# A change to a kernel

A Trainium2 kernel in Tile for eight cores. Each change is traced through the code before it is run; then its result is given, and at the end why.

## The inputs

From the reference program:

~~~python
kernel_name = 'mk_seq_postln_d1_jaxref_r8_65ff3b'
~~~

The reference program's inputs, by name, type and shape, before any split over the cores:

~~~text
L0_attn_hidden_states: bfloat16 [2, 1024, 128]
L0_attn_Wq: bfloat16 [128, 128]
L0_attn_bq: bfloat16 [128]
L0_attn_Wk: bfloat16 [128, 128]
L0_attn_bk: bfloat16 [128]
L0_attn_Wv: bfloat16 [128, 128]
L0_attn_bv: bfloat16 [128]
L0_ffn_ln1_g: bfloat16 [128]
L0_ffn_ln1_b: bfloat16 [128]
L0_ffn_ln2_g: bfloat16 [128]
L0_ffn_ln2_b: bfloat16 [128]
L0_ffn_wq: bfloat16 [128, 128]
L0_ffn_bq: bfloat16 [128]
L0_ffn_wk: bfloat16 [128, 128]
L0_ffn_bk: bfloat16 [128]
L0_ffn_wv: bfloat16 [128, 128]
L0_ffn_bv: bfloat16 [128]
L0_ffn_wo: bfloat16 [128, 128]
L0_ffn_bo: bfloat16 [128]
L0_ffn_gate_w: bfloat16 [128, 8]
L0_ffn_gate_b: bfloat16 [8]
L0_ffn_w1: bfloat16 [8, 128, 512]
L0_ffn_b1: bfloat16 [8, 512]
L0_ffn_w2: bfloat16 [8, 512, 128]
L0_ffn_b2: bfloat16 [8, 128]
~~~

## The kernel

This version passes the check below. Parts that the changes do not touch are left out, as marked.

~~~python
import contextlib
import math
import concourse.bass as bass
from concourse import mybir
BF = mybir.dt.bfloat16
F16 = mybir.dt.float16
F32 = mybir.dt.float32
I32 = mybir.dt.int32
U32 = mybir.dt.uint32
ACT = mybir.ActivationFunctionType
OP = mybir.AluOpType
AX = mybir.AxisListType
ENG = mybir.EngineType
EPS = 1e-5
# ... lines 15 to 22 stand in the diff
    return {"L0_attn_hidden_states": ("core_a", None, None)}
def redo_with_row_max(tc, ins, out, w, j4, b4):
    nc = tc.nc
    ident, colb, xg = w["ident"], w["colb"], w["xg"]
    with (
        tc.sbuf_pool(name="r_const", bufs=1) as cp,
        tc.sbuf_pool(name="r_work", bufs=2) as wp,
        tc.psum_pool(name="r_S", bufs=1) as psS,
        tc.psum_pool(name="r_T", bufs=1) as psT,
        tc.psum_pool(name="r_M", bufs=2) as psM,
    ):
        f32 = lambda shape, name: cp.tile(shape, F32, name="r_" + name)
        tmp = lambda shape, name: wp.tile(shape, F32, tag=name, name="r_" + name)
# ... lines 36 to 58 left out
        io = lambda t, pat, base: nc.gpsimd.iota(
            t, pattern=pat, base=base, channel_multiplier=0, allow_small_or_imprecise_dtypes=True
# ... lines 61 to 65 left out
        for t in (row, key):
            c = tmp([128, 8, 16], "edge")
            nc.vector.tensor_scalar(c[:], t[:], -1.0, 15.0, op0=OP.mult, op1=OP.add)
            nc.vector.tensor_tensor(out=t[:], in0=t[:], in1=c[:], op=OP.mult)
        nc.vector.tensor_tensor(out=dist[:], in0=dist[:], in1=dist[:], op=OP.mult)
        nc.vector.tensor_scalar(dist[:], dist[:], 1.5, None, op0=OP.is_gt)
        nc.vector.tensor_tensor(out=dist[:], in0=dist[:], in1=row[:], op=OP.mult)
        nc.vector.tensor_tensor(out=dist[:], in0=dist[:], in1=key[:], op=OP.mult)
        nc.vector.tensor_scalar(dist[:], dist[:], 0.5, -1e30, op0=OP.is_gt, op1=OP.mult)
# ... lines 75 to 77 left out
        pt = psT.tile([128, 2048], BF, tag="t", name="r_t")
        for c in range(8):
            nc.tensor.transpose(pt[:, c * 128 : c * 128 + 128], xg[:, c, :], ident[:])
        nc.vector.tensor_copy(
            XT[:].rearrange("k (p c) -> k c p", c=8), pt[:, 0:1024].rearrange("k (c p) -> k c p", p=128)
        )
        pt = psT.tile([128, 2048], BF, tag="t", name="r_t")
        for i in range(3):
            nc.tensor.transpose(pt[:, i * 128 : i * 128 + 128], w["wqkv"][:, i, :], ident[:])
        nc.vector.tensor_copy(WT[:].rearrange("k i f -> k (i f)"), pt[:, 0:384])
        def queries(t, wq, bias, src):
# ... lines 89 to 91 left out
            nc.vector.tensor_scalar(q[:], p[:, 0:128], bias, None, op0=OP.add)
            for h in range(16):
                nc.vector.tensor_scalar(Qm[:, t, h, :], q[:], hm[:, h : h + 1], None, op0=OP.mult)
        def attend(t, mask):
            o = tmp([128, 128], "o")
            for h in range(16):
# ... lines 98 to 102 left out
                if mask is None:
                    nc.vector.tensor_scalar(sm[:], s[:], SCALE, None, op0=OP.mult)
                else:
                    nc.vector.tensor_scalar(sm[:], s[:], SCALE, None, op0=OP.mult)
                    nc.vector.tensor_tensor(
                        out=sm[:].rearrange("p (b k) -> p b k", k=64), in0=sm[:].rearrange("p (b k) -> p b k", k=64),
                        in1=mask.unsqueeze(2).broadcast_to([128, 16, 64]), op=OP.add,
                    )
                mx = tmp([128, 1], "mx")
                nc.vector.tensor_reduce(out=mx[:], in_=sm[:], op=OP.max, axis=AX.X)
                nc.vector.tensor_scalar(mx[:], mx[:], -1.0, None, op0=OP.mult)
                p = tmp([128, 1024], "p")
                total = tmp([128, 1], "total")
                nc.scalar.activation(p[:], sm[:], ACT.Exp, bias=mx[:])
                nc.vector.tensor_reduce(out=total[:], in_=p[:], op=OP.add, axis=AX.X)
                ptr = psT.tile([128, 1024], F32, tag="t", name="r_tf")
# ... lines 119 to 130 left out
                nc.vector.tensor_scalar(o[:, h * 8 : h * 8 + 8], po[:, 0:8], rec[:], None, op0=OP.mult)
            return o
        def normalise(dst, y):
            st, mv, rs = tmp([128, 6], "st"), tmp([128, 2], "mv"), tmp([128, 1], "rs")
            nc.vector.bn_stats(st[:], y)
            nc.vector.bn_aggr(mv[:], st[:])
            nc.scalar.activation(rs[:], mv[:, 1:2], ACT.Ln, bias=eps[:])
            nc.scalar.activation(rs[:], rs[:], ACT.Exp, scale=-0.5)
            nc.vector.tensor_scalar(dst, y, mv[:, 0:1], rs[:], op0=OP.subtract, op1=OP.mult)
# ... lines 140 to 147 left out
        nc.vector.tensor_tensor(
            out=y[:], in0=res[:], in1=w["bvb"][:].unsqueeze(1).broadcast_to([128, 2, 128]), op=OP.add
        )
        x1 = f32([128, 2, 128], "x1")
        x2t = f32([128, 2, 128], "x2t")
        for t in range(2):
            queries(t, WT[:, 0, :], vcol(0), XT[:, bass.ds(j4 * 256 + t * 128, 128)])
        for i in range(2):
# ... lines 156 to 158 left out
            nc.vector.tensor_scalar(KT[:, sl], p[:], vcol(1), None, op0=OP.add)
# ... lines 160 to 165 left out
        for t in range(2):
            o = attend(t, mask[:, t, :])
            nc.vector.tensor_tensor(out=y[:, t, :], in0=y[:, t, :], in1=o[:], op=OP.add)
# ... lines 169 to 172 left out
            nc.vector.tensor_scalar(
                mine[:, t * 128 : t * 128 + 128], p[:, 0:128], vcol(2), vcol(3), op0=OP.mult, op1=OP.add
            )
        with tc.collective(
            replica_groups=[list(range(8))], shared_outs=[every[:], fin_all[:]], sems=2
        ) as cc:
# ... lines 179 to 184 left out
            for i in range(2):
# ... lines 186 to 188 left out
                nc.vector.tensor_scalar(KT[:, sl], p[:], vcol(5), None, op0=OP.add)
# ... lines 190 to 194 left out
            nc.vector.tensor_copy(bvc[:], vec[:, 8:9].broadcast_to([128, 128]))
# ... lines 196 to 198 left out
            nc.vector.tensor_tensor(out=bo2[:], in0=p[:, 0:128], in1=w["bob"][:], op=OP.add)
            vtf, B1C, b2f = f32([32, 128], "vtf"), f32([128, 32], "B1C"), f32([8, 128], "b2f")
            nc.vector.tensor_copy(vtf[:], w["vt"][:])
            nc.vector.tensor_copy(b2f[:], w["b2s"][:])
# ... lines 203 to 205 left out
            for t in range(2):
# ... lines 207 to 212 left out
                xt = x2t[:, t, :]
                nc.vector.tensor_tensor(out=xt, in0=p[:, 0:128], in1=bo2[:], op=OP.add)
                nc.vector.tensor_tensor(out=xt, in0=xt, in1=x1[:, t, :], op=OP.add)
# ... lines 216 to 219 left out
                nc.vector.tensor_scalar(h2[:], p[:, 0:128], vcol(6), vcol(7), op0=OP.mult, op1=OP.add)
                p = mm()
                nc.tensor.matmul(p[:, 0:8], h2[:], gwf[:], start=True, stop=True)
                lg, mx, oh = tmp([128, 8], "lg"), tmp([128, 8], "mx8"), tmp([128, 8], "oh")
                ix = wp.tile([128, 8], U32, tag="ix", name="r_ix")
                nc.vector.tensor_tensor(out=lg[:], in0=p[:, 0:8], in1=w["gb"][:], op=OP.add)
                nc.vector.max(mx[:], lg[:])
                nc.vector.max_index(ix[:], mx[:], lg[:])
                nc.vector.tensor_tensor(
                    out=oh[:], in0=w["iota"][:], in1=ix[:, 0:1].broadcast_to([128, 8]), op=OP.is_equal
                )
                p = transposed_rows = mm()
                nc.tensor.transpose(p[0:8, 0:128], oh[:], idf[:])
# ... lines 233 to 235 left out
                nc.tensor.matmul(p[:, 0:128], ohT[:], b2f[:], start=True, stop=True)
                acc = tmp([128, 128], "acc")
                nc.vector.tensor_tensor(out=acc[:], in0=p[:, 0:128], in1=xt, op=OP.add)
                nc.vector.tensor_tensor(out=acc[:], in0=acc[:], in1=x1[:, t, :], op=OP.add)
                for e in range(8):
# ... lines 241 to 252 left out
                    nc.vector.scalar_tensor_tensor(
                        out=acc[:], in0=p[:, 0:128], scalar=oh[:, e : e + 1], in1=acc[:], op0=OP.mult, op1=OP.add
                    )
                normalise(fin[:, t * 128 : t * 128 + 128], acc[:])
# ... lines 257 to 272 left out
def main_pass(tc, ins, out, cp):
# ... lines 274 to 277 left out
    AD = F16
    with (
        tc.sbuf_pool(name="work", bufs=2) as wp,
# ... lines 281 to 284 left out
    ):
# ... lines 286 to 298 left out
        nc.gpsimd.affine_select(
            out=ident[:], in_=ident[:], compare_op=OP.is_equal, fill=0.0, base=0,
            pattern=[[-1, 128]], channel_multiplier=1,
# ... lines 302 to 310 left out
        nc.gpsimd.affine_select(
            out=hm[:], in_=hm[:], compare_op=OP.is_ge, fill=0.0, base=0,
            pattern=[[-8, 16]], channel_multiplier=1,
        )
        nc.gpsimd.affine_select(
            out=hm[:], in_=hm[:], compare_op=OP.is_ge, fill=0.0, base=7,
            pattern=[[8, 16]], channel_multiplier=-1,
        )
        nc.gpsimd.dma_start(out=colb[:, 0:1], in_=A("bq")[:].unsqueeze(1))
        warm = cp.tile([128, 512], BF, name="warm")
        nc.vector.memset(warm[:], 0.0)
        pid = nc.partition_id()
        pw = psS.tile([128, 1024], F32, tag="S", name="pw")
        def keep_pe(k, tile=pw, n=512):
            for _ in range(k):
                nc.tensor.matmul(tile[:, 0:n], warm[:, 0:128], warm[:, 0:n], start=True, stop=True)
# ... lines 327 to 332 left out
        nc.sync.dma_start(out=bvb[:], in_=A("bv")[:].unsqueeze(0).broadcast_to([128, 128]))
        nc.sync.dma_start(out=xb[0:64, 1, :], in_=x2[bass.ds(j4 * 192 + 256, 64), :])
        for g, base in enumerate((0, 960, 64, 896)):
            nc.sync.dma_start(
                out=xb[64 + 16 * g : 80 + 16 * g, 1, :],
                in_=x2[base : base + 64, :].rearrange("(p c) f -> p c f", c=4)[:, bass.ds(j4, 1), :],
# ... lines 339 to 351 left out
        nc.sync.dma_start(out=bob[:], in_=Fn("bo")[:].unsqueeze(0).broadcast_to([128, 128]))
# ... lines 353 to 356 left out
        gb = cp.tile([128, 8], BF, name="gb")
        nc.sync.dma_start(out=gb[:], in_=Fn("gate_b")[:].unsqueeze(0).broadcast_to([128, 8]))
        b2s = cp.tile([8, 128], BF, name="b2s")
        nc.sync.dma_start(out=b2s[:], in_=Fn("b2")[:, :])
# ... lines 361 to 364 left out
        def load_experts():
            nc.vector.tensor_copy(w1s[:, 0, 0:1], mine[1][:, 0:1])
            nc.sync.dma_start(out=w1s[:], in_=Fn("w1").rearrange("e h f -> h e f"))
        def load_experts2():
            nc.vector.tensor_copy(w2s[:, 0, 0:1], every[0][:, 0, 0:1])
            nc.sync.dma_start(out=w2s[:], in_=Fn("w2").rearrange("e (c f) h -> f (e c) h", f=128))
# ... lines 371 to 378 left out
        nc.vector.tensor_reduce(out=hm4[:], in_=hm[:].rearrange("p (r a) -> p a r", a=4), op=OP.add, axis=AX.X)
        nc.vector.tensor_copy(HM4[:], hm4[:].unsqueeze(2).broadcast_to([128, 4, 128]))
        VEC = cp.tile([128, 9], F32, name="VEC")
        nc.gpsimd.tensor_copy(VEC[:, 0:1], colb[:, 0:1])
        nc.gpsimd.tensor_tensor(out=bqm[:], in0=hm4[:], in1=colb[:, 0:1].broadcast_to([128, 4]), op=OP.mult)
        HM = cp.tile([128, 16, 128], AD, name="HM")
        for h in (8, 12, 0, 4):
            nc.gpsimd.tensor_copy(HM[:, h : h + 4, :], hm[:, h : h + 4].unsqueeze(2).broadcast_to([128, 4, 128]))
# ... lines 387 to 390 left out
        iota = cp.tile([128, 8], U32, name="iota")
        nc.gpsimd.iota(iota[:], pattern=[[1, 8]], base=0, channel_multiplier=0)
# ... lines 393 to 410 left out
        pts = [
            psO.tile([128, 1024], BF, tag="O", name="pt0"),
            psO.tile([128, 1024], BF, tag="O", name="pt1"),
# ... lines 414 to 439 left out
        def mask_heads(dst, q, h0, h1):
            nc.vector.tensor_tensor(
                out=dst[:, h0:h1, :], in0=q.unsqueeze(1).broadcast_to([128, h1 - h0, 128]), in1=HM[:, h0:h1, :],
                op=OP.mult,
# ... lines 444 to 448 left out
        pqa = psO.tile([128, 512], F32, tag="O", name="pqa")
# ... lines 450 to 452 left out
        pkw = psO.tile([128, 512], F32, tag="O", name="pkw")
# ... lines 454 to 460 left out
        nc.vector.scalar_tensor_tensor(
            out=Qm4[:, 2:4, :], in0=pq[:, 0:128].unsqueeze(1).broadcast_to([128, 2, 128]), scalar=bq1,
            in1=HM4[:, 2:4, :], op0=OP.add, op1=OP.mult,
        )
        nc.scalar.copy(KW[:], pkw[:, 0:320])
        nc.vector.tensor_scalar(Qs[:, 0:192], pq[:, 0:192], bq1, None, op0=OP.add)
# ... lines 467 to 491 left out
        def qB():
# ... lines 493 to 498 left out
            nc.vector.tensor_scalar(Qs[:, 192:256], pq[:, 0:64], bq1, None, op0=OP.add)
# ... lines 500 to 509 left out
        def resid():
            nc.gpsimd.tensor_tensor(
                out=xbv[:], in0=xb[:], in1=bvb[:].unsqueeze(1).broadcast_to([128, 2, 128]), op=OP.add
# ... lines 513 to 516 left out
        def safe_count():
            cl = wp.tile([128, 4, 16], F32, tag="cl", name="cl")
            nc.vector.tensor_scalar(cl[:], chk[:], SUM_LO, SUM_HI, op0=OP.max, op1=OP.min)
            nc.vector.tensor_tensor(out=cl[:], in0=cl[:], in1=chk[:], op=OP.is_equal)
            with nc.allow_low_precision("a count up to 64"):
                nc.vector.tensor_reduce(out=fin[0][:, 128:129], in_=cl[:], op=OP.add, axis=AX.XY)
        def all_safe():
            pc = psM.tile([128, 512], F32, tag="m", name="pc")
            nc.tensor.matmul(pc[0:1, 0:8], ones[:], fin_all[0][:, :, 128], start=True, stop=True)
            tot = cp.tile([1, 1], F32, name="tot")
            nc.vector.tensor_reduce(out=tot[:], in_=pc[0:1, 0:8], op=OP.add, axis=AX.X)
            bad = cp.tile([1, 1], I32, name="bad")
            nc.vector.tensor_scalar(bad[:], tot[:], GOOD, None, op0=OP.not_equal)
            return nc.values_load(bad[:], min_val=0, max_val=1, skip_runtime_bounds_check_because="a comparison result")
        with tc.collective(
            replica_groups=[list(range(8))],
            shared_outs=[every[0][:], every[1][:], fin_all[0][:], fin_all[1][:]],
            sems=4,
        ) as cc:
            class Job:
                def __init__(self, pair, KQ, O, V, shift, fix, tot, sset):
                    self.pair, self.KQ, self.O, self.V = pair, KQ, O, V
                    self.shift, self.fix, self.tot, self.sset = shift, fix, tot, sset
                def S(self):
                    self.s = psS.tile([128, 1024], F32, tag="S", name="S")
                    self.pieces, calls = [], []
                    for k, unit in enumerate(self.pair):
                        off = 512 * k
                        for i, (vc, q0, nq, hs) in enumerate(unit):
                            n = len(hs) * nq
                            calls.append((i, k, vc, q0, nq, hs, off, n))
                            self.pieces.append((off, nq, vc, q0, hs))
                            off += n
                        self.width = off
                    for (i, k, vc, q0, nq, hs, off, n) in sorted(calls):
                        nc.tensor.matmul(
                            self.s[:, off : off + n], *self.KQ(vc, hs, q0, nq), start=True, stop=True,
                        )
                def E(self):
                    self.p = pp.tile([128, 1024], BF, tag="P", name="P")
                    w = self.width
                    nc.scalar.activation(self.p[:, 0:w], self.s[:, 0:w], ACT.Exp, bias=self.shift, scale=SCALE)
                def F(self):
                    return any([self.fix(self.p, off, nq, vc, hs) for (off, nq, vc, q0, hs) in self.pieces])
                def PV(self):
                    O, sset = self.O(), self.sset
                    for (off, nq, vc, q0, hs) in self.pieces:
                        if len(hs) == 16:
                            assert sset
                            for r in range(4):
                                nc.tensor.matmul(
                                    O[:, 16 + 4 * r : 20 + 4 * r, :], self.p[:, off + r * 128 : off + r * 128 + 128],
                                    V1[:, vc, 4 * r : 4 * r + 4, :], start=False, stop=(vc == 6), skip_group_check=True,
                                )
                            continue
                        for a, h in enumerate(hs):
                            n = sset.get(h, 0) + nq
                            first = not sset
                            sset[h] = n
                            nc.tensor.matmul(
                                O[q0 : q0 + nq, h, :], self.p[:, off + a * nq : off + (a + 1) * nq], self.V(vc, h),
                                start=first, stop=(n == self.tot), skip_group_check=True,
                            )
            def s1_jobs(t):
                u = []
                hsr = [list(range(4 * r, 4 * r + 4)) for r in range(4)]
                if t == 0:
                    for c in (0, 8, 9):
# ... lines 585 to 595 stand in the diff
                if vc == 8:
                    nc.gpsimd.memset(v[0:64, :, 64:128], 0.0)
                elif vc == 9:
                    nc.gpsimd.memset(v[64:128, :, 0:64], 0.0)
                return vc >= 8
            def fixB(P, off, nq, vc, hs):
                if vc == 7:
                    v = P[:, off : off + 256].rearrange("p (h q) -> p h q", h=4)
                    nc.gpsimd.memset(v[:, :, 32:48], 0.0)
                return vc == 7
            nofix = lambda *a: False
            def rstd(var, name, scale=None, act=False):
                rs = wp.tile([128, 1], F32, tag="rs" + name, name="rs")
                if act:
                    nc.scalar.activation(rs[:], var, ACT.Ln, bias=epst[:])
                    nc.scalar.activation(rs[:], rs[:], ACT.Exp, scale=-0.5)
                    return rs
                ve = wp.tile([128, 1], F32, tag="ve" + name, name="ve")
                if scale is None:
                    nc.vector.tensor_scalar(ve[:], var, EPS, None, op0=OP.add)
                else:
                    nc.vector.tensor_scalar(ve[:], var, scale, EPS * EPS, op0=OP.mult, op1=OP.add)
                nc.gpsimd.tensor_tensor(out=rs[:], in0=ve[:], in1=mhalf[:], op=OP.pow)
                return rs
            def stats(y):
                st = wp.tile([128, 6], F32, tag="st", name="st")
                nc.vector.bn_stats(st[:], y)
                mv = wp.tile([128, 2], F32, tag="mv", name="mv")
                nc.vector.bn_aggr(mv[:], st[:])
                return mv[:, 0:1], mv[:, 1:2]
            def normed(O, k, dst):
                rec = wp.tile([128, 16], F32, tag="rec", name="rec")
                nc.vector.reciprocal(rec[:], O[:, 0:16, 8])
                nc.vector.tensor_tensor(
                    out=dst.rearrange("p (h d) -> p h d", d=8), in0=O[:, 0:16, 0:8],
                    in1=rec[:].unsqueeze(2).broadcast_to([128, 16, 8]), op=OP.mult,
                )
                nc.vector.tensor_copy(chk[:, k, :], O[:, 0:16, 8])
            og = cp.tile([128, 16, 9], F32, name="og")
            def take_diag():
                nc.vector.tensor_copy(og[:], OT["1", 1][:, 16:32, :])
            def add_diag():
                for a in range(4):
                    nc.tensor.matmul(
                        OT["1", 1][64:96, a:16:4, :], identf[:, 32 * a : 32 * a + 32],
                        og[:].rearrange("p (r a) d -> p r a d", a=4)[:, :, a, :], start=False, stop=False,
                        skip_group_check=True,
# ... lines 643 to 646 left out
            class Fin1:
                def __init__(self, t):
                    self.t = t
                def a(self, O):
                    t = self.t
                    self.y = y = wp.tile([128, 128], F32, tag="y", name="y")
                    normed(O, t, y[:])
                    nc.vector.tensor_tensor(out=y[:], in0=y[:], in1=xbv[:, t, :], op=OP.add)
                    self.m, self.v = stats(y[:])
                    rs = rstd(self.v, "a", 1.0 + EPS)
                    self.z = wp.tile([128, 128], AD, tag="z", name="z")
                    nc.vector.tensor_scalar(self.z[:], y[:], self.m, rs[:], op0=OP.subtract, op1=OP.mult)
                def b(self):
                    t = self.t
                    pz = psM.tile([128, 1024], AD, tag="m", name="pz")
                    nc.tensor.transpose(pz[:, 0:128], self.z[:], ident16[:])
                    nc.vector.tensor_scalar(mine[t][:], pz[:, 0:128], g1, b1l, op0=OP.mult, op1=OP.add)
                    inc = cc.remote_dma_broadcast_einops(
                        every[t][:], mine[t][:], remote_sem=cc.sems[t], repeat="R p f -> S p R f"
                    )
                    cc.wait_inc(cc.sems[t], inc, acquire=[every[t][:]])
                def c(self):
                    t = self.t
                    pq = psM.tile([128, 512], F32, tag="m", name="pq2")
                    nc.tensor.matmul(pq[:, 0:128], w2x[:, 0, :], mine[t][:], start=True, stop=True)
                    q2 = wp.tile([128, 128], AD, tag="q2", name="q2")
                    nc.vector.tensor_scalar(q2[:], pq[:, 0:128], bq2, None, op0=OP.add)
                    mask_heads(Q2m[:, t], q2[:], 0, 8)
                    mask_heads(Q2m[:, t], q2[:], 8, 16)
                def x1(self):
                    rs1 = rstd(self.v, "b")
                    nc.vector.tensor_scalar(
                        x1[:, self.t, :], self.y[:], self.m, rs1[:], op0=OP.subtract, op1=OP.mult
                    )
                def d(self):
                    t = self.t
                    pk = psM.tile([128, 512], F32, tag="m", name="pk3")
                    nc.tensor.matmul(pk[:], w2x[:, 1, :], every[t][:, bass.ds(b4, 4), :], start=True, stop=True)
                    nc.vector.tensor_copy(K2T[:, t, 0:128], pk[:, 0:128])
                    nc.vector.tensor_copy(K2T[:, t, 128:512], pk[:, 128:512])
# ... lines 687 to 690 left out
                        nc.tensor.matmul(
                            pv[:, s * 128 : s * 128 + 128], every[t][:, bass.ds(b4 + s, 1), :], w2x[:, 2, :],
                            start=True, stop=True,
                        )
                    nc.vector.tensor_copy(V2[:, 4 * t : 4 * t + 4, :, 0:8], r4(pv[:]))
            bo2 = cp.tile([128, 128], F32, name="bo2")
            bvc = cp.tile([128, 128], BF, name="bvc")
            B1C = cp.tile([128, 32], F32, name="B1C")
            NB1 = cp.tile([128, 32], F32, name="NB1")
            B1b = cp.tile([128, 32], BF, name="B1b")
            bw = cp.tile([128, 8], AD, name="bw")
            b2f = [cp.tile([128, 128], AD, name=f"b2f{t}") for t in range(2)]
            for t in range(2):
# ... lines 704 to 716 stand in the diff
                nc.tensor.matmul(pb[:, 0:128], bvc[:], w2x[:, 3, :], start=True, stop=True)
                nc.vector.tensor_tensor(out=bo2[:], in0=pb[:, 0:128], in1=bob[:], op=OP.add)
                pt = psM.tile([128, 1024], BF, tag="m", name="ptv")
                nc.tensor.transpose(pt[:, 0:32], vt[:], ident[0:32, 0:32])
                nc.vector.tensor_copy(B1C[:], pt[:, 0:32])
                nc.vector.tensor_scalar(NB1[:], B1C[:], -1.0, None, op0=OP.mult)
                nc.vector.tensor_copy(B1b[:], pt[:, 0:32])
            fold = {}
            def fold1(e):
                if e == 0:
                    fold["p"] = psM.tile([128, 512], F32, tag="m", name="pf")
                pf = fold["p"]
                for c in range(4):
                    i = e * 4 + c
                    nc.tensor.matmul(
                        pf[:, e : e + 1], w2s[:, i, :], B1b[:, i : i + 1], start=(c == 0), stop=(c == 3),
                    )
                if e == 7:
                    nc.vector.tensor_copy(bw[:], pf[:, 0:8])
# ... lines 736 to 749 stand in the diff
                    normed(O, 2 + t, self.on[:])
                def pre(self):
                    self.x1b = wp.tile([128, 128], F32, tag="x1b", name="x1b")
                    nc.gpsimd.tensor_tensor(out=self.x1b[:], in0=x1[:, self.t, :], in1=bo2[:], op=OP.add)
                def b(self):
                    pz = psM.tile([128, 1024], AD, tag="m", name="pzo")
                    nc.tensor.transpose(pz[:, 0:128], self.on[:], ident16[:])
                    self.onT = wp.tile([128, 128], AD, tag="onT", name="onT")
                    nc.vector.tensor_copy(self.onT[:], pz[:, 0:128])
                def c(self):
                    po = psM.tile([128, 512], F32, tag="m", name="po")
# ... lines 761 to 768 stand in the diff
                    nc.gpsimd.tensor_tensor(out=self.acc0[:], in0=self.x2t[:], in1=x1[:, self.t, :], op=OP.add)
                def d(self):
                    pz = psM.tile([128, 1024], AD, tag="m", name="pz2")
                    nc.tensor.transpose(pz[:, 0:128], self.z[:], ident16[:])
                    self.h2 = wp.tile([128, 128], AD, tag="h2", name="h2")
                    nc.vector.tensor_scalar(self.h2[:], pz[:, 0:128], g2, b2l, op0=OP.mult, op1=OP.add)
# ... lines 775 to 796 stand in the diff
                        nc.tensor.matmul(
# ... lines 798 to 805 stand in the diff
                    else:
                        nc.vector.tensor_tensor(
                            out=mid[:].rearrange("p (c q) -> p c q", c=4),
                            in0=pm[:].rearrange("p (c q) -> p c q", c=4),
# ... lines 810 to 815 stand in the diff
                    self.ohT = wp.tile([8, 128], AD, tag="ohT", name="ohT")
                    nc.vector.tensor_copy(self.ohT[:], pz[0:8, 0:128])
                def gate3(self):
                    pbb = psO.tile([128, 512], F32, tag="O", name="pbb")
                    nc.tensor.matmul(pbb[:, 0:128], self.ohT[:], b2f[self.t][0:8, :], start=True, stop=True)
# ... lines 821 to 847 stand in the diff
                        fin_all[t][:], fin[t][:], remote_sem=cc.sems[2 + t], repeat="R p f -> S p R f"
                    )
                    cc.wait_inc(cc.sems[2 + t], inc, acquire=[fin_all[t][:]])
            OT = {}
            def O1(t):
                def get():
                    if ("1", t) not in OT:
                        OT["1", t] = psO.tile([128, 16 + 16 * t, 9], F32, tag="O", name=f"O1{t}")
                    return OT["1", t]
                return get
            def O2(t):
                def get():
                    if ("2", t) not in OT:
                        OT["2", t] = psO.tile([128, 16, 9], F32, tag="O", name=f"O2{t}")
                    return OT["2", t]
                return get
            def kq(K, Q):
                return lambda vc, hs, q0, nq: (K(vc, slice(0, 128)), Q[:, hs[0] : hs[0] + len(hs), q0 : q0 + nq])
            def kq_rows(K, Q):
                def get(vc, hs, q0, nq):
                    rows = slice(hs[0] * 8, hs[0] * 8 + 32)
# ... lines 869 to 872 left out
                    return KC[rows, :]
                if vc >= 8:
                    lo = {8: 0, 9: 128, 10: 192}[vc]
                    return KW[rows, lo : lo + 128]
                return KT[rows, vc * 128 : vc * 128 + 128]
            V1f = lambda vc, h: V1[:, vc, h, :]
            K2f = lambda vc, rows: K2T[rows, vc // 4, (vc % 4) * 128 : (vc % 4) * 128 + 128]
            V2f = lambda vc, h: V2[:, vc, h, :]
            jobs = []
            for t in range(2):
                ss = {}
                tot = 384 if t == 0 else 128 + 128 + 112
                jobs += [
                    Job(p, kq(K1f, Qm[:, t]), O1(t), V1f, 0.0, fixA if t == 0 else fixB, tot, ss) for p in s1_jobs(t)
                ]
            for j in jobs[0:ROWS]:
                j.KQ = kq_rows(K1f, Qm4)
            nA1 = 6
            n1 = len(jobs)
            s2 = []
            for t in range(2):
                ss = {}
                us = [[(vc, 0, 128, list(range(4 * r, 4 * r + 4)))] for vc in range(8) for r in range(4)]
                s2 += [
                    Job(us[i : i + 2], kq(K2f, Q2m[:, t]), O2(t), V2f, -SHIFT2, nofix, 1024, ss)
                    for i in range(0, 32, 2)
                ]
            jobs += s2[0:8] + s2[16 : 16 + COVER] + s2[8:16] + s2[16 + COVER :]
            n = len(jobs)
            nA2 = n1 + 16 + COVER
            f1 = [Fin1(t) for t in range(2)]
            tl = [Tail(0, False), Tail(1, True)]
            fill, pre = {}, {}
            before = lambda i, f: pre.setdefault(i, []).append(f)
            at = lambda i, f: fill.setdefault(i, []).append(f)
            at(0, qB)
            at(1, lambda: vB([1, 2, 3, 4]))
            at(2, lambda: vB([5, 6, 7, 10]))
            at(2, resid)
# ... lines 912 to 926 stand in the diff
            at(s + 3, f1[1].b)
            at(s + 4, f1[1].c)
            at(s + 6, f1[1].d)
            at(s + 7, f1[1].e)
            at(s + 3, load_experts)
            at(s + 8, f1[1].x1)
            at(s + 9, biases)
            at(s + 10, tl[0].pre)
            at(s + 10, tl[1].pre)
            for e in range(8):
                at(s + 10 + e // 2, lambda e=e: fold1(e))
            at(s + 15, fold2)
            s = nA2 - 1
            t0 = tl[0]
# ... lines 941 to 957 stand in the diff
            jobs[1].E()
            pwo = psO.tile([128, 512], F32, tag="O", name="pwo")
            keep_pe(2, pwo)
            vA()
            keep_pe(1, pwo)
            pend = []
            for i in range(n):
                if i + 2 < n:
                    jobs[i + 2].S()
                    jobs[i + 2].E()
                for f in pre.get(i, []):
                    f()
                for j in pend:
                    j.PV()
                pend = []
                if jobs[i].F():
                    pend.append(jobs[i])
                else:
                    jobs[i].PV()
                for f in fill.get(i, []):
                    f()
            spool.close()
            mids = lambda b: out[b, 128:896, :].rearrange("(j p) f -> p j f", p=192)
            with tc.psum_pool(name="psT", bufs=4) as psT:
                t1 = tl[1]
                def keep_warm(k):
# ... lines 984 to 1006 stand in the diff
                t1.fin2()
                flag = all_safe()
            for b in range(2):
# ... lines 1010 to 1016 stand in the diff
                )
        kept = dict(
            ident=ident, hm=hm, colb=colb, xg=xg, w2x=w2x, gw=gw, w1s=w1s, w2s=w2s, wqkv=wqkv, bvb=bvb, bob=bob,
            vt=vt, b2s=b2s, gb=gb, iota=iota, j4=j4, b4=b4,
        )
    return flag, kept
~~~

## The check

Each version is built for the chip and then run in the instruction-level simulator with its race detector on. The run must end, and the outputs must be finite and agree with the reference within bounds. A version can fail by a data race, a semaphore race, a deadlock, NaN or inf, wrong values, a read of memory that it has not written, or a refusal by the build. The simulator fills memory that was never written with NaN and refuses most reads of bytes that still belong to an earlier tile. Tile gives a tile its slot at its first write; tiles of one tag take their slots in the order in which the code first writes them, while other ready work may be reordered; a deadlock over slots is found when the kernel is built.

## Change 1, to the kernel above

~~~diff
--- before.py
+++ after.py
@@ -15,8 +15,8 @@
 SCALE = 1.0 / math.sqrt(8.0)
 SHIFT2 = 50.0
 FW = (130, 128)
-ROWS, COVER = 2, 1
-ACT_E = (0, 2, 3, 5, 7)
+ROWS, COVER = 2, 2
+ACT_E = ((4, 5, 6, 7), (0, 2, 3, 5, 7))
 SUM_LO, SUM_HI = 1e-26, 1e30
 GOOD = 8.0 * 128 * 64
 def input_shard_spec():
@@ -585,11 +585,11 @@
                         u += [[(c, 0, 128, hs)] for hs in hsr]
                     u = u[0:2] + u[4:12] + u[2:4]
                 else:
-                    u += [[(0, 0, 128, hs)] for hs in hsr]
-                    u += [[(c, 64, 32, list(range(16)))] for c in (2, 3, 4, 5, 6)]
+                    g = [[(c, 64, 32, list(range(16)))] for c in (2, 3, 4, 5, 6)]
                     near = [[(9, 0, 64, hs), (10, 0, 64, hs)] for hs in hsr]
                     w = [[(1, 64, 48, hs), (7, 64, 64, hs)] for hs in hsr]
-                    u += [w[0], near[0], w[1], near[1], w[2], near[2], w[3], near[3]]
+                    c0 = [[(0, 0, 128, hs)] for hs in hsr]
+                    u += c0[0:2] + g + [w[0], near[0], w[1], near[1], w[2], near[2], w[3], near[3]] + c0[2:4]
                 return [u[i : i + 2] for i in range(0, len(u), 2)]
             def fixA(P, off, nq, vc, hs):
                 v = P[:, off : off + 512].rearrange("p (h q) -> p h q", h=4)
@@ -704,13 +704,14 @@
                 nc.gpsimd.memset(b2f[t][:], 0.0)
             esel = cp.tile([128, 8, 128], AD, name="esel")
             nc.gpsimd.tensor_copy(esel[:], ident16[:, 0:8].unsqueeze(2).broadcast_to([128, 8, 128]))
-            dvsel = cp.tile([8, 1], F32, name="dvsel")
-            nc.gpsimd.memset(dvsel[:], 1.0)
-            for e in ACT_E:
-                nc.gpsimd.affine_select(
-                    out=dvsel[:], in_=dvsel[:], compare_op=OP.not_equal, fill=0.0, base=-e,
-                    pattern=[[0, 1]], channel_multiplier=1,
-                )
+            dvsel = [cp.tile([8, 1], F32, name=f"dvsel{t}") for t in range(2)]
+            for t in range(2):
+                nc.gpsimd.memset(dvsel[t][:], 1.0)
+                for e in ACT_E[t]:
+                    nc.gpsimd.affine_select(
+                        out=dvsel[t][:], in_=dvsel[t][:], compare_op=OP.not_equal, fill=0.0, base=-e,
+                        pattern=[[0, 1]], channel_multiplier=1,
+                    )
             def biases():
                 pb = psM.tile([128, 512], F32, tag="m", name="pb")
                 nc.gpsimd.tensor_copy(bvc[:], VEC[:, 8:9].broadcast_to([128, 128]))
@@ -736,14 +737,15 @@
             def fold2():
                 pt = psM.tile([128, 1024], AD, tag="m", name="ptf")
                 nc.tensor.transpose(pt[0:8, 0:128], bw[:], ident16[:])
-                nc.vector.tensor_tensor(out=b2f[0][0:8, :], in0=pt[0:8, 0:128], in1=b2s[:], op=OP.add)
-                nc.vector.scalar_tensor_tensor(
-                    out=b2f[1][0:8, :], in0=pt[0:8, 0:128], scalar=dvsel[:], in1=b2s[:], op0=OP.mult, op1=OP.add
-                )
+                for t in range(2):
+                    nc.vector.scalar_tensor_tensor(
+                        out=b2f[t][0:8, :], in0=pt[0:8, 0:128], scalar=dvsel[t][:], in1=b2s[:], op0=OP.mult, op1=OP.add
+                    )
+            late = [None]
             class Tail:
                 def __init__(self, t, exposed):
                     self.t, self.exposed = t, exposed
-                    self.mids, self.pms = {}, {}
+                    self.mids, self.pms, self.pys = {}, {}, {}
                 def a(self, O):
                     t = self.t
                     self.on = wp.tile([128, 128], AD, tag="on", name="on")
@@ -761,8 +763,10 @@
                     nc.tensor.matmul(po[:, 0:128], self.onT[:], w2x[:, 3, :], start=True, stop=True)
                     self.x2t = wp.tile([128, 128], F32, tag="x2t", name="x2t")
                     nc.vector.tensor_tensor(out=self.x2t[:], in0=po[:, 0:128], in1=self.x1b[:], op=OP.add)
-                    m, v = stats(self.x2t[:])
-                    rs = rstd(v, "c", act=self.exposed)
+                    self.m, v = stats(self.x2t[:])
+                    self.rs = rstd(v, "c", act=self.exposed)
+                def c2(self):
+                    m, rs = self.m, self.rs
                     self.z = wp.tile([128, 128], AD, tag="z2", name="z2")
                     nc.vector.tensor_scalar(self.z[:], self.x2t[:], m, rs[:], op0=OP.subtract, op1=OP.mult)
                     self.acc0 = wp.tile([128, 128], F32, tag="acc0", name="acc0")
@@ -775,22 +779,25 @@
                 def gate(self):
                     pg = psM.tile([128, 512], F32, tag="m", name="pg")
                     nc.tensor.matmul(pg[:, 0:8], self.h2[:], gw[:], start=True, stop=True)
-                    lgt = wp.tile([128, 8], F32, tag="lgt", name="lgt")
-                    nc.vector.tensor_tensor(out=lgt[:], in0=pg[:, 0:8], in1=gb[:], op=OP.add)
-                    mx = wp.tile([128, 8], F32, tag="mx", name="mx")
-                    nc.vector.max(mx[:], lgt[:])
-                    ix = wp.tile([128, 8], U32, tag="ix", name="ix")
-                    nc.vector.max_index(ix[:], mx[:], lgt[:])
+                    self.lgt = wp.tile([128, 8], F32, tag="lgt", name="lgt")
+                    nc.vector.tensor_tensor(out=self.lgt[:], in0=pg[:, 0:8], in1=gb[:], op=OP.add)
+                def ga(self):
+                    self.mx = wp.tile([128, 8], F32, tag="mx", name="mx")
+                    nc.vector.max(self.mx[:], self.lgt[:])
+                def gb(self):
+                    self.ix = wp.tile([128, 8], U32, tag="ix", name="ix")
+                    nc.vector.max_index(self.ix[:], self.mx[:], self.lgt[:])
+                def gc(self):
                     self.oh = wp.tile([128, 8], F32, tag="oh", name="oh")
                     nc.vector.tensor_tensor(
-                        out=self.oh[:], in0=iota[:], in1=ix[:, 0:1].broadcast_to([128, 8]), op=OP.is_equal
+                        out=self.oh[:], in0=iota[:], in1=self.ix[:, 0:1].broadcast_to([128, 8]), op=OP.is_equal
                     )
                     if not self.exposed:
                         self.ohb = wp.tile([128, 8], AD, tag="ohb", name="ohb")
                         nc.vector.tensor_copy(self.ohb[:], self.oh[:])
                 def w1(self, e):
-                    if self.exposed:
-                        pm = psT.tile([128, 512], F32, tag="t", name="pmt")
+                    if late[0]:
+                        pm = late[0].tile([128, 512], F32, tag="t", name="pmt")
                     else:
                         pm = psM.tile([128, 512], F32, tag="m", name="pm")
                     for f in range(4):
@@ -798,8 +805,11 @@
                             pm[:, f * 128 : f * 128 + 128], w1s[:, e, f * 128 : f * 128 + 128], self.h2[:],
                             start=True, stop=True,
                         )
+                    self.pms[e] = pm
+                def relu(self, e):
+                    pm = self.pms[e]
                     mid = wp.tile([128, 512], AD, tag="mid", name="mid", bufs=4)
-                    if self.exposed and e in ACT_E:
+                    if e in ACT_E[self.t]:
                         for f in range(4):
                             sl = slice(f * 128, f * 128 + 128)
                             nc.scalar.activation(mid[:, sl], pm[:, sl], ACT.Relu, bias=B1C[:, e * 4 + f : e * 4 + f + 1])
@@ -810,6 +820,9 @@
                             in1=NB1[:, e * 4 : e * 4 + 4].unsqueeze(2).broadcast_to([128, 4, 128]), op=OP.max,
                         )
                     self.mids[e] = mid
+                def wr(self, e):
+                    self.w1(e)
+                    self.relu(e)
                 def gate2(self):
                     pz = psM.tile([128, 1024], AD, tag="m", name="pz3")
                     nc.tensor.transpose(pz[0:8, 0:128], self.ohb[:], ident16[:])
@@ -821,27 +834,33 @@
                     nc.vector.tensor_tensor(out=self.acc0[:], in0=pbb[:, 0:128], in1=self.acc0[:], op=OP.add)
                 def w2(self, e):
                     mid = self.mids[e]
-                    if self.exposed:
+                    if late[0]:
                         py = psM.tile([128, 512], F32, tag="m", name="py")
-                        nc.tensor.matmul(py[:, 0:128], esel[:, e, :], b2f[self.t][:], start=True, stop=False)
                     else:
                         py = psO.tile([128, 512], F32, tag="O", name="py")
+                    if self.exposed:
+                        nc.tensor.matmul(py[:, 0:128], esel[:, e, :], b2f[self.t][:], start=True, stop=False)
                     for f in range(4):
                         nc.tensor.matmul(
                             py[:, 0:128], mid[:, f * 128 : f * 128 + 128], w2s[:, e * 4 + f, :],
                             start=(not self.exposed and f == 0), stop=(f == 3),
                         )
-                    eng = nc.vector
-                    eng.scalar_tensor_tensor(
-                        out=self.acc0[:], in0=py[:, 0:128], scalar=self.oh[:, e : e + 1], in1=self.acc0[:],
+                    self.pys[e] = py
+                def acc(self, e):
+                    nc.vector.scalar_tensor_tensor(
+                        out=self.acc0[:], in0=self.pys[e][:, 0:128], scalar=self.oh[:, e : e + 1], in1=self.acc0[:],
                         op0=OP.mult, op1=OP.add,
                     )
+                def wa(self, e):
+                    self.w2(e)
+                    self.acc(e)
                 def fin1(self):
                     self.m, v = stats(self.acc0[:])
                     self.rs = rstd(v, "f", act=self.exposed)
                 def fin2(self):
                     t = self.t
-                    nc.vector.tensor_scalar(
+                    eng = nc.vector if self.exposed else nc.gpsimd
+                    eng.tensor_scalar(
                         fin[t][:, 0:128], self.acc0[:], self.m, self.rs[:], op0=OP.subtract, op1=OP.mult
                     )
                     inc = cc.remote_dma_broadcast_einops(
@@ -912,15 +931,15 @@
             at(3, lambda: kfull(0))
             at(4, lambda: kfull(1))
             at(nA1, vecs)
-            at(nA1 + 5, take_diag)
-            before(nA1 + 8, add_diag)
+            at(nA1 + 4, take_diag)
+            before(nA1 + 6, add_diag)
             s = nA1 - 1
             at(s, lambda: f1[0].a(OT["1", 0]))
             at(s + 3, f1[0].b)
             at(s + 4, f1[0].c)
             at(s + 9, f1[0].x1)
             before(s + 7, f1[0].d)
-            at(s + 7, f1[0].e)
+            at(s + 8, f1[0].e)
             at(s + 7, load_experts2)
             s = n1 - 1
             at(s, lambda: f1[1].a(OT["1", 1]))
@@ -941,17 +960,16 @@
             at(s, lambda: t0.a(OT["2", 0]))
             at(s + 1, t0.b)
             at(s + 2, t0.c)
+            at(s + 2, t0.c2)
             at(s + 5, t0.d)
-            at(s + 6, t0.gate)
-            at(s + 6, lambda: t0.w1(0))
+            for f in (t0.gate, t0.ga, t0.gb, t0.gc, lambda: t0.wr(0)):
+                at(s + 6, f)
             at(s + 7, t0.gate2)
-            at(s + 7, lambda: t0.w1(1))
+            at(s + 7, lambda: t0.wa(0))
             at(s + 8, t0.gate3)
-            at(s + 8, lambda: t0.w2(0))
-            for e in range(2, 8):
-                at(s + 7 + e, lambda e=e: t0.w1(e))
-                at(s + 7 + e, lambda e=e: t0.w2(e - 1))
-            at(s + 15, lambda: t0.w2(7))
+            for e in range(1, 4):
+                at(s + 6 + 2 * e, lambda e=e: t0.wr(e))
+                at(s + 7 + 2 * e, lambda e=e: t0.wa(e))
             jobs[0].S()
             jobs[0].E()
             jobs[1].S()
@@ -984,23 +1002,49 @@
                     for _ in range(k):
                         pw = psT.tile([128, 512], F32, tag="t", name="pw")
                         nc.tensor.matmul(pw[:], warm[:, 0:128], warm[:], start=True, stop=True)
+                late[0] = psT
                 t1.a(OT["2", 1])
+                t0.wr(4)
+                t1.b()
+                t0.wr(5)
+                t1.c()
+                t0.w2(4)
+                t0.acc(4)
+                keep_warm(1)
+                t0.w1(6)
                 safe_count()
+                t1.c2()
+                t0.relu(6)
+                t0.w1(7)
+                t0.w2(5)
+                t1.d()
+                t0.acc(5)
+                t1.gate()
+                t1.w1(0)
+                t1.ga()
+                t1.w1(1)
+                t0.w2(6)
+                t1.gb()
+                t0.acc(6)
+                t1.gc()
+                t1.relu(0)
+                t1.relu(1)
+                t0.relu(7)
+                t1.wr(2)
+                t1.wr(3)
+                t1.wa(0)
+                t1.wr(4)
+                t1.wa(1)
+                t1.wr(5)
+                t0.wa(7)
+                t1.wa(2)
                 t0.fin1()
-                t1.b()
-                keep_warm(2)
-                t1.c()
+                t1.wr(6)
+                t1.wa(3)
                 t0.fin2()
-                keep_warm(6)
-                t1.d()
-                keep_warm(1)
-                t1.gate()
-                for e in range(4):
-                    t1.w1(e)
-                for e in range(8):
-                    t1.w2(e)
-                    if e + 4 < 8:
-                        t1.w1(e + 4)
+                t1.wr(7)
+                for e in range(4, 8):
+                    t1.wa(e)
                 for b in range(2):
                     nc.sync.dma_start(out=mids(b)[0:128], in_=fin_all[0][:, 4 * b : 4 * b + 4, 0:128])
                 t1.fin1()
@@ -1010,7 +1054,7 @@
                 eng = (nc.sync, nc.scalar)[b]
                 eng.dma_start(out=mids(b)[128:192], in_=fin_all[1][0:64, 4 * b : 4 * b + 4, :])
             for g, base in enumerate((0, 960, 64, 896)):
-                eng = (nc.sync, nc.gpsimd, nc.scalar, nc.gpsimd)[g]
+                eng = (nc.sync, nc.gpsimd, nc.gpsimd, nc.gpsimd)[g]
                 eng.dma_start(
                     out=out[:, base : base + 64, :].rearrange("b (p j) f -> p b (j f)", j=4),
                     in_=fin_all[1][64 + 16 * g : 80 + 16 * g, :, :].rearrange("p (b j) f -> p b (j f)", b=2),
~~~

### Trace

1. Hunks in order.
- Constants: `COVER` goes from 1 to 2; `ACT_E` becomes one tuple per query tile.
- `s1_jobs(1)`: two of the four `c0` units move to the end. This touches PSUM tile `OT["1", 1]` (tag "O").
- `dvsel`: two [8,1] tiles; `fold2` scales both `b2f` tiles.
- `Tail`: `c` splits into `c`/`c2`, `gate` into `gate/ga/gb/gc`, `w1` into `w1/relu`, `w2` into `w2/acc`. Tags "m", "t", "O", "mid" are touched.
- `fin2` of tile 0 moves to GpSimd.
- Fill schedule: `take_diag`, `add_diag`, `f1[0].e` and tile 0's experts move.
- Final block: tile 0's experts 4 to 7 are interleaved with tile 1, using `late[0] = psT`.
- One output DMA moves from scalar to gpsimd.

2. `COVER = 2`. Tile 0's first-phase jobs number 6, as nA1 = 6 has it. Tile 1 has 17 units, so 9 jobs, and n1 = 15. Then n = 47 and nA2 = 15+16+2 = 33, so s = 32 for tile 0's tail. The last fill is `wa(3)` at s+13 = 45, within 0..46. Cover jobs sit at 23 and 24. Their `S` is issued at trips 21 and 22, after `f1[1].c` at 18. Job 25 is the first to need `K2T[:, 1]`; its `S` is issued at 23, after `f1[1].d` at 20. No fill is lost.

3. Expert bias. For t = 0, `dvsel[0]` is zero at 4 to 7 and one at 0 to 3. `relu` takes ACT with the bias for exactly 4 to 7, and the vector path uses `max` with `NB1`, which needs the folded bias. `gate3` uses `b2f[0]`, which matches. `fold2` runs at fill 29 and `gate3` at 40. The scalar is [8,1] in SBUF with one PSUM tensor input, which is legal.

4. Names. `def gb(self)` is a class attribute, while `in1=gb[:]` inside `gate` resolves to the enclosing function's tile, since class scope is invisible to methods. `self.m` is set in `c`, read in `c2`, and overwritten only in `fin1`. The `mv` tag has two buffers; the third `stats` in this phase, `t0.fin1`, needs `t0.c`'s tile, whose readers ended in `t0.c2`.

5. `fin2` on GpSimd: `acc0`, `self.m`, `self.rs` and `fin[0]` are SBUF tiles, both pointers are F32, and no PSUM operand appears. `safe_count` writes column 128 before `t0.fin2` sends the tile. Legal.

6. Do the four "mid" slots deadlock? First writes in the final block are m4, m5, m6, n0, n1, m7, n2, n3, n4, n5, n6, n7. n3 needs n0's slot, yet `t1.wr(3)` precedes `t1.wa(0)`. `t1.w2(0)` needs only n0 and a tag "m" tile, so it is ready and may go ahead of the blocked `relu(3)`. n4 waits for n1 (`wa(1)`) and n5 for m7 (`t0.wa(7)`); neither depends on the blocked tile. n6 and n7 follow `wa(2)` and `wa(3)`. The order of "m" tiles is py0, py1, py7, py2, and each reads an earlier mid. No cycle.

7. Tag "t", four slots: pm4, pm5, pw, pm6, pm7, pm0, pm1. pm7 needs `relu(4)` and pm0 needs `relu(5)`, both earlier in code; pw has no reader. Tag "m": py5 is open across `t1.d`, but `pz2` can take the slot of py4, which `acc(4)` frees earlier in code. `late[0]` selects `psT` only after `spool.close()`. These close.

8. Score layout of the new order. The pairs are 6: (c0_0, c0_1); 7: (g2, g3); 8: (g4, g5); 9: (g6, w0); 10: (n0, w1); 11: (n1, w2); 12: (n2, w3); 13: (n3, c0_2); 14: (c0_3). A `w` unit has 192+256 = 448 columns and is always second, so `E` reads no gap below 512. `kfull(1)` at fill 4 precedes job 7's `S` at trip 5.

9. Diagonal. Job 9 contains vc 7, so `F` is true and its `PV` runs at trip 10 before the fills. `take_diag` is at fill 10 and sees all of vc 2 to 6. `add_diag` is at trip 12, ahead of the pended `PV` of job 11. Its output [64:96] covers one complete quadrant. For heads 8 to 15 the bits there are clear, so it overwrites; later writes add. This part is sound.

10. Written bits for heads 8 to 15. Only job 6's first matmul has `start=first`, because `first = not sset`. It writes 128 rows, so the whole bank's bits are cleared on four quadrants. Heads 0 to 7 are then written by c0 on all rows. Heads 8 to 11 previously received c0 before any `w` unit; now their c0 is in job 13. In rows 96..127 the first write is now w2 of job 11: `(1, 64, 48, hs)`, i.e. `O[64:112, h, :]`, start False.

11. Does the next piece, `(7, 64, 64, hs)` to `O[64:128, h, :]`, meet clear bits at rows 112..127? The Trainium skill's page "PSUM — Partial Sum Buffer" says that a matmul write sets the bit for the whole 32-partition quadrant and column, while data on inactive partitions stays untouched. So the 48-row write sets the bits for rows 96..127 but stores only 96..111. The 64-row write then adds at 112..127 to bytes that no matmul of this tile has stored. Nothing filled them: `add_diag` stops at row 96, near units cover 0..63, the g units use columns 16 to 31. The same holds for heads 12 to 15 through w3 in job 12.

12. Can the order of the pieces rescue it? `self.pieces` is appended as the unit lists them, vc 1 before vc 7, and `PV` walks it in that order. Before the change, c0 had stored all 128 rows for every head first, so the 48-row write was harmless. Tile 0's reordered c0 is no parallel: the units printed for it are 128 rows.

13. What those bytes hold: `OT["1", 1]` takes a tag "O" slot that earlier tiles such as `pqa` and `pkw` used. Accumulating there is a read of another tile's bytes. If taken as plain numbers, it would give wrong denominators and values for 16 queries of eight heads. With bits kept strictly per element the same writes would overwrite and be right; the page says trn2 does not behave so.

14. Output DMA: the third group moves to the gpsimd queue and reads the same bytes; its slices are unchanged.

15. Weighing: slots, names, schedule and operands close. The one fault is the partial-quadrant first write at rows 112..127 of heads 8 to 15, present on every schedule under the quadrant rule. The forecast is a refused accumulation onto an earlier tile's bytes; wrong values is the alternative. The remaining doubt is whether the written bits are followed per quadrant or per element.

Verdict before the run: it reads memory that it has not written, or goes out of bounds (chance of passing: 45 in 100).

### Result

The version read memory that it had not written, or went out of bounds.

~~~text
concourse.bass_interp.WorkerFailure: Worker process crashed during simulation: 1 (exit code 1), 3 (exit code 1), 4 (exit code 1), 5 (exit code 1), 6 (exit code 1), 7 (exit code 1)
Worker 1 raised RuntimeError: Attempt to read data for psum tensor O11_458 (id: 29) accessed memory that's potentially conflicting with
- pwo_314 (line 977, id: 14)
(The other workers' errors are in this exception's `raised`, and on stderr.)
~~~

## Trying a fix

Steps 10 and 11 found it: `O11_458` is `OT["1", 1]`, and the 64-row write adds at rows 112..127, where heads 8 to 15 still hold bytes of `pwo_314`. Their `c0` units must store all rows first, so they belong ahead of `w[2]`, `w[3]` and `add_diag`.

~~~diff
--- before.py
+++ after.py
@@ -590,5 +590,5 @@
                     w = [[(1, 64, 48, hs), (7, 64, 64, hs)] for hs in hsr]
                     c0 = [[(0, 0, 128, hs)] for hs in hsr]
-                    u += c0[0:2] + g + [w[0], near[0], w[1], near[1], w[2], near[2], w[3], near[3]] + c0[2:4]
+                    u += c0[0:2] + g + [w[0]] + c0[2:4] + [near[0], w[1], near[1], w[2], near[2], w[3], near[3]]
                 return [u[i : i + 2] for i in range(0, len(u), 2)]
             def fixA(P, off, nq, vc, hs):
~~~

Job 10 becomes the two late `c0` units and needs no fix, so every head has all 128 rows stored before `add_diag` at trip 12. Units still number 17, each `w` unit stays second in its pair, and `take_diag` still follows job 9. Column gaps and head totals are unchanged. The crash came during simulation, so a race or a wrong value in the interleaved tail may still be hidden; that is the main doubt. Chance of passing: 82 in 100.

The patched version passed the check.

The pass confirms that storing the `c0` rows of heads 8 to 15 ahead of `w[2]` and `w[3]` removes the read; it was not run on a chip. The patch cures the fault, giving up only the late place of `c0[2:4]`. "must store all rows first" is too strong: the vc 7 piece ahead of vc 1 would also cover rows 96..127. `add_diag` did not need them first, as step 9 shows.

## Why change 1 failed

The deciding rule comes from the PSUM page of the Trainium skill: any matmul write sets the written bits of its columns for the whole 32-partition quadrant and leaves inactive rows' data alone. In the passing kernel all four 128-row `c0` units came first and stored every row.

On a chip only the checker would likely object (not run). The only owner the message names is `pwo`, whose printed writes, `keep_pe(2, pwo)` and `keep_pe(1, pwo)`, are zero products over the full bank. The stray addition would add 0.

The trace in hindsight. The forecast was right. Steps 10 and 11 decided it.

Step 13 is false where it says the leftover bytes "would give wrong denominators and values". The owner named is `pwo`, written by `keep_pe` from `warm`, which is memset to 0.0, so the leftovers are zeros and the sums would stay right. Step 15 repeats this with "wrong values is the alternative".

The result settles step 15's doubt for the check: under per-element bits those rows would be overwritten, not read. The other counts hold on recount: 9 jobs for tile 1, n1 = 15, n = 47, nA2 = 33, and 192+256 = 448 columns. The patched version keeps them all.

To carry over. When matmuls that share a PSUM tile are reordered, check that, once the bits are cleared, the first write into each 32-partition quadrant and column covers every row that later accumulating matmuls name, or that those rows of the tile were set to zero before; a partial first write sets the bits of rows it did not store. To judge harm on a chip, look at what the slot's previous tile left there.
